# A change to a kernel

A Trainium2 kernel in Tile. Each change is traced through the code before it is run; then its result is given, and at the end why.

## The inputs

From the reference program:

~~~python
kernel_name = 'mk_adj_ffn_d2_adj_256_5bc4c6'
~~~

The reference program's inputs, by name, type and shape:

~~~text
x: float32 [128, 64, 256]
adj: float32 [128, 64, 64]
L0_gnn_epsilon: float32 []
L0_gnn_W1: float32 [256, 1024]
L0_gnn_b1: float32 [1024]
L0_gnn_rms_weight: float32 [1024]
L0_gnn_W2: float32 [1024, 256]
L0_gnn_b2: float32 [256]
L0_ffn_gate_w: float32 [64, 256]
L0_ffn_lattice_weights: float32 [64, 256, 256]
L0_ffn_out_w: float32 [256, 256]
L0_ffn_out_b: float32 [256]
L0_ffn_ln_g: float32 [256]
L0_ffn_ln_b: float32 [256]
L1_gnn_W_rel: float32 [256, 256]
L1_gnn_b_rel: float32 [256]
L1_gnn_W_root: float32 [256, 256]
L1_gnn_ln_gamma: float32 [256]
L1_gnn_ln_beta: float32 [256]
L1_ffn_Wg: float32 [256, 8]
L1_ffn_bg: float32 [8]
L1_ffn_bias: float32 [8]
L1_ffn_W1: float32 [8, 256, 512]
L1_ffn_b1: float32 [8, 512]
L1_ffn_W2: float32 [8, 512, 256]
L1_ffn_b2: float32 [8, 256]
~~~

## The kernel

This version passes the check below. Parts that the changes do not touch are left out, as marked.

~~~python
from contextlib import ExitStack
import concourse.bass as bass
import concourse.tile as tile
from concourse import mybir
from concourse.bass import ds, ts
from concourse.masks import make_identity, make_upper_triangular
from concourse._compat import with_exitstack
F32 = mybir.dt.float32
BF16 = mybir.dt.bfloat16
I32 = mybir.dt.int32
U32 = mybir.dt.uint32
ENG = mybir.EngineType
# ... lines 13 to 16 left out
PSUM = bass.MemoryType.PSUM
P = 128
def rows_of(vec, n=P):
    return bass.AP(tensor=vec.tensor, offset=vec.offset, ap=[[0, n], [1, vec.shape[0]]])
class Ops:
    def __init__(self, nc, small, ident, eps):
        self.nc, self.small, self.ident, self.eps = nc, small, ident, eps
    def std(self, out, var, eps, scale=1.0):
        self.nc.scalar.activation(out, var, AF.Sqrt, bias=self.eps[eps], scale=scale)
# ... lines 26 to 49 left out
    def rstd(self, var, eps, out=None):
        if out is None:
            out = self.small.tile([P, var.shape[1]], F32, name="rstd")
        self.nc.scalar.activation(out, var, AF.Ln, bias=self.eps[eps], scale=1.0)
        self.nc.scalar.activation(out, out, AF.Exp, scale=-0.5)
# ... lines 55 to 62 left out
    def transpose(self, pt, x):
        n = x.shape[1]
        for k in range(2):
            for t in range(n):
                self.nc.tensor.transpose(pt[:, k, ts(t, P)], x[:, t, ts(k, P)], self.ident)
def chain(blocks, make, key=None):
    key = key or make.__name__
    def advance(b, n=1):
# ... lines 71 to 73 left out
        for _ in range(n):
            if next(B[key], B) is B:
                break
    return advance
class Router:
    def __init__(self, tc, pool, small, dram, n, D, E, K, T, pg, S, epoch, name, R, likely, halves, total=None, like=None):
        nc = tc.nc
        self.tc, self.nc, self.pool, self.small = tc, nc, pool, small
        self.n, self.D, self.E, self.K, self.T, self.pg, self.S, self.name = n, D, E, K, T, pg, S, name
# ... lines 83 to 91 left out
        self.W = D + 2
        assert T == 2 and epoch == 4 and n % self.EP == 0 and S % pg == 0 and (5 * T * P <= S or S >= n)
        assert self.pages <= 4 * P and self.spare + pg < 2 ** 24
        if like is None:
# ... lines 96 to 101 left out
        self.R = R
# ... lines 103 to 105 left out
        self.total, self.each = total, (1 if total is not None else K)
# ... lines 107 to 114 left out
        if self.J > 1:
            self.nth = self.iota([P, self.J, E], [[1, self.J], [0, E]], 0, "nth")
            self.end, self.delta, self.alloc, self.none = (
                pool.tile([P, E], F32, name=name + x) for x in ("endrow", "delta", "alloc", "none"))
            self.used = pool.tile([P, 1], F32, name=name + "used")
            for t, v in ((self.delta, 0), (self.alloc, 1), (self.used, E), (self.none, 1)):
                nc.gpsimd.memset(t, float(v))
            nc.vector.tensor_scalar(self.end, self.base, float(S), None, op0=ALU.add)
        self.filler = pool.tile([P, pg // P, self.W], F32, name=name + "filler")
        nc.gpsimd.memset(self.filler, 0.0)
        fill_to = self.filler[:, :, D].bitcast(I32)
        if total is None:
            self.answer = dram.tile([n * K, D], F32, name=name + "y")
            nc.gpsimd.iota(fill_to, pattern=[[0, pg // P]], base=n * K, channel_multiplier=0)
        else:
            nc.gpsimd.iota(fill_to, pattern=[[P, pg // P]], base=n, channel_multiplier=1)
            for i in range(2):
                nc.sync.dma_start(out=total[n + i * pg:n + (i + 1) * pg, :].rearrange("(t p) d -> p t d", p=P),
                                  in_=self.filler[:, :, :D])
        self.table = dram.tile([self.spare + (pg if total is None else 2 * pg), self.W], F32, name=name + "x")
        self.taken = None
        self.fill(nc.sync, self.spare)
    def look(self, m):
# ... lines 138 to 144 stand in the diff
        v.tensor_scalar(t, self.map[:, 0, :m], float(self.spare), None, op0=ALU.subtract)
        v.tensor_mul(t, t, self.taken[:, :m])
        v.memset(self.firsts, 0.0)
        v.tensor_scalar(self.firsts[:, :m], t, float(self.spare), None, op0=ALU.add)
        self.full_pages -= m
        if self.total is not None:
            nc, pg, more = self.nc, self.pg, self.pool.tile([P, self.pg // P], I32, name=self.name + "more")
            nc.gpsimd.iota(more, pattern=[[P, pg // P]], base=self.n + pg, channel_multiplier=1)
            self.fill(nc.sync, self.spare + pg)
            with nc.allow_non_contiguous_dma(reason="a column"):
                nc.sync.dma_start(out=self.table[self.spare + pg:self.spare + 2 * pg, self.D:self.D + 1].bitcast(I32)
                                  .rearrange("(t p) d -> p (t d)", p=P), in_=more)
            self.full_pages = -(-(self.K * self.n - self.E * (2 * self.pg - 1) - m * self.pg) // (2 * self.pg)) * 2
    def look_back(self):
        self.seen = self.pool.tile([P, self.E], F32, name=self.name + "seen")
        self.nc.vector.tensor_sub(self.seen, self.run[:, 0, :], self.base)
    def iota(self, shape, pattern, m, name):
        t = self.pool.tile(shape, F32, name=self.name + name)
        i = self.small.tile([P, 320], I32, name="iota", bufs=1)[:, :t.free_size()]
        if len(shape) == 3:
            i = i.rearrange("p (a b) -> p a b", b=shape[2])
        self.nc.gpsimd.iota(i, pattern=pattern, base=0, channel_multiplier=m)
        self.nc.vector.tensor_copy(t, i)
# ... lines 168 to 170 left out
        self.run = counts.tile([P, self.T, self.E], F32, name=self.name + "run")
# ... lines 172 to 174 left out
    def alone(self, ins, group, *others):
        for g in (group, *others):
            self.tc.declare_no_dep(ins, group=self.name + g, reason="disjoint rows")
        self.tc.add_to_no_dep_group(self.name + group, ins)
    def fill(self, engine, row):
# ... lines 180 to 182 left out
        self.alone(i.ins, "fill", "send", "late", "full")
    def choosing(self, logits, B):
        nc, T, E, K, n = self.nc, self.T, self.E, self.K, self.name
# ... lines 186 to 201 left out
        if K > 2:
            marks = self.work.tile([P, T, E], BF16, name=n + "marks")
            B["marks"] = [marks]
            with nc.allow_low_precision("a token's experts differ: each sum is 0 or 1"):
# ... lines 206 to 212 left out
        v, E, S, n = self.nc.vector, self.E, float(self.S), self.name
        t, new, cum = (self.work.tile([P, E], F32, name=n + x, bufs=1) for x in ("t", "new", "cum"))
        run = lambda: self.run[:, 0, :]
# ... lines 216 to 277 left out
        nc, T, K, D, n = self.nc, self.T, self.K, self.D, self.name
# ... lines 279 to 286 left out
        D, d = self.D, b * self.T * P * self.each
# ... lines 288 to 298 left out
    def placing(self, B):
        nc, T, E, K, n = self.nc, self.T, self.E, self.K, self.name
        hot = B["hot"]
        pos, cnt = self.psum[:, 0], self.psum[:, 1]
        run = self.run
        self.run = self.counts.tile([P, T, E], F32, name=n + "run")
# ... lines 305 to 308 left out
        place = self.work.tile([P, T, E], F32, name=n + "place", bufs=1)
        nc.vector.tensor_add(place, pos, run)
        yield
        if self.J > 1:
            over = self.work.tile([P, T, E], F32, name=n + "over", bufs=1)
            nc.vector.tensor_tensor(over, place, self.end.unsqueeze(1).to_broadcast([P, T, E]), op=ALU.is_ge)
# ... lines 315 to 317 left out
            nc.vector.tensor_add(place, place, over)
            yield
        prod = self.work.tile([P, T, K, E], F32, name=n + "prod", bufs=1)
        nc.vector.tensor_mul(prod, hot.rearrange("p t e k -> p t k e"), place.unsqueeze(2).to_broadcast([P, T, K, E]))
# ... lines 322 to 328 left out
    def send(self, row, xs, late, ranks=None, tiles=None):
        groups = ("late", "send") if late else ("send", "late")
# ... lines 331 to 336 left out
    def reply(self, i, x, y):
        d = self.nc.gpsimd.indirect_dma_start(
            out=self.answer[:, :],
            out_offset=bass.IndirectOffsetOnAxis(ap=x[:, self.D:self.D + 1].bitcast(I32), axis=0),
            in_=y, in_offset=None, bounds_check=self.n * self.K - 1, oob_is_err=False)
        self.alone(d.ins, "reply")
        if i >= self.R * self.E:
            self.tc.add_to_no_dep_group(self.name + "last", d.ins)
# ... lines 345 to 351 left out
    def page_table(self, scratch):
# ... lines 353 to 355 left out
        def small(shape, _):
# ... lines 357 to 361 left out
        run, cnt = self.run[:, 0, :], small([E], "cnt")
# ... lines 363 to 379 left out
        if self.taken is not None:
            v.tensor_sub(full, full, self.taken)
        v.tensor_scalar(first, full, float(self.R), None, op0=ALU.min)
# ... lines 383 to 386 left out
        if self.halves:
            ends, upto = small([E], "ends"), small([E], "upto")
            count = small([1], "count")
            v.scalar_tensor_tensor(ends, left, 0.0, part, op0=ALU.is_gt, op1=ALU.subtract)
            v.tensor_tensor_scan(upto, ends, self.zero[:, :E], 0.0, op0=ALU.add, op1=ALU.add)
            v.scalar_tensor_tensor(count, upto[:, E - 1:E], float(self.likely_pages - self.likely_halves),
                                   cum[:, V - 1:V], op0=ALU.add, op1=ALU.max)
        if self.seen is None:
            v.tensor_copy(self.total_pages, count)
        else:
            far = small([1], "far")
            v.scalar_tensor_tensor(cnt, first, -float(pg), self.seen, op0=ALU.mult, op1=ALU.add)
            if self.taken is not None:
# ... lines 400 to 404 left out
        kind, two, three, exp, nth, row, no = (
            small([4], x) for x in ("pkind", "ptwo", "pthree", "pexp", "pnth", "prow", "pno"))
# ... lines 407 to 419 left out
        v.scalar_tensor_tensor(nth, two, float(self.R), nth, op0=ALU.mult, op1=ALU.add)
# ... lines 421 to 424 left out
        if self.taken is not None:
# ... lines 426 to 436 left out
        v.tensor_scalar(no, kind, float(V), None, op0=ALU.is_lt)
# ... lines 438 to 452 left out
    def page_lists(self, scratch):
# ... lines 454 to 461 left out
        run, cnt, full, left, big, half, two, one, row = self.run[:, 0, :], *(small(E) for _ in range(8))
# ... lines 463 to 476 left out
        exp, nth, no = (small(4) for _ in range(3))
        most = small(1)
        for m, (num, step) in enumerate(((two, 2 * pg), (one, pg), (half, 0))):
# ... lines 480 to 482 left out
            elif m == 1:
# ... lines 484 to 511 left out
    def fill_end(self, e, engine, issuer):
        if e % 4 == 0:
            _, self.ends = self.nc.values_load_multi_w_load_instructions(
                self.last[0:1, e:e + 4], engines=[engine], min_val=0, max_val=self.spare - self.pg,
                skip_runtime_bounds_check_because="the rows of an expert end in its chunk")
        self.fill(issuer, self.ends[e % 4])
    def load(self, what, i, engine):
        top = (self.spare, self.E - 1)[what % 2]
        _, v = self.nc.values_load_multi_w_load_instructions(
# ... lines 521 to 523 left out
    def needed(self, n):
        _, (v,) = self.nc.values_load_multi_w_load_instructions(
# ... lines 526 to 528 left out
    def load_first(self, e, engine):
        _, v = self.nc.values_load_multi_w_load_instructions(
            self.firsts[0:1, e:e + 4], engines=[engine], min_val=0, max_val=self.spare,
            skip_runtime_bounds_check_because="a first page, or that of zeros")
        return v
    def fetch_first(self, row, out):
        d = self.nc.sync.dma_start(out=out, in_=self.table[ds(row, self.pg), :].rearrange("(t p) d -> p t d", p=P))
        self.tc.declare_no_dep(d.ins, group=self.name + "late", reason="full pages get no rows")
    def fetch_rows(self, row, out, n):
        self.nc.sync.dma_start(out=out, in_=self.table[ds(row, n), :].rearrange("(t p) d -> p t d", p=min(n, P)))
    def fetch(self, i, row, out, n=None):
        d = self.nc.sync.dma_start(out=out, in_=self.table[ds(row, n or self.pg), :].rearrange("(t p) d -> p t d", p=P))
        if i < self.full_pages:
            self.tc.declare_no_dep(d.ins, group=self.name + "fill", reason="full pages have no filler rows")
            self.tc.add_to_no_dep_group(self.name + "full", d.ins)
def staggered(n, stages, first=0):
    for s in range(first + min(lag for lag, _ in stages), n + max(lag for lag, _ in stages)):
        for lag, f in stages:
            if first <= s - lag < n:
                f(s - lag)
@with_exitstack
def two_layer_gnn_moe_kernel(ctx: ExitStack, tc: tile.TileContext, a: dict, out: bass.AP):
    nc = tc.nc
    x_in, adjT = a["x"], a["adjT"]
    N, D = x_in.shape
    G = adjT.shape[1]
    assert D == 2 * P and 2 * G == P
    KD = D // P
    T = 2
    C = T * P
    NB = N // C
    E0 = a["L0_ffn_lattice_weights"].shape[0]
    H0 = a["L0_gnn_W1"].shape[1]
# ... lines 562 to 568 stand in the diff
    FOLD = 2
    LOOK = 20
    KF = F1 // P
    ctx.enter_context(tc.manual_schedule(engines={ENG.PE, ENG.DVE, ENG.Activation}))
    const = ctx.enter_context(tc.tile_pool(name="const", bufs=1))
    small = ctx.enter_context(tc.tile_pool(name="small", bufs=3))
    counts = ctx.enter_context(tc.tile_pool(name="counts", bufs=3))
    dram = ctx.enter_context(tc.tile_pool(name="dram", bufs=1, space=bass.MemoryType.DRAM))
    ident = const.tile([P, P], F32, name="ident")
    make_identity(nc, ident)
    eps = {}
    for i, v in enumerate((1e-5, 1e-6, 1e-10)):
        eps[v] = const.tile([P, 1], F32, name=f"eps{i}")
        nc.gpsimd.memset(eps[v], v)
    ops = Ops(nc, small, ident, eps)
    def load_rows(pool, name, engine=nc.scalar):
        t = pool.tile([P, a[name].shape[0]], F32, name="r_" + name)
        engine.dma_start(out=t, in_=rows_of(a[name]))
        return t
    def load_columns(pool, name, engine=nc.scalar):
        t = pool.tile([P, a[name].shape[0] // P], F32, name="c_" + name)
        with nc.allow_non_contiguous_dma(reason="small vector"):
            engine.dma_start(out=t, in_=a[name].rearrange("(c p) -> p c", p=P))
        return t
    def load_matrix(pool, name, engine=nc.scalar):
        t = pool.tile([P, a[name].shape[0] // P, a[name].shape[1]], F32, name="m_" + name)
        engine.dma_start(out=t, in_=a[name].rearrange("(k p) f -> p k f", p=P))
        return t
    def row_parts(rest, name):
        part = small.tile([P, D], BF16, name="part", bufs=1)
        out = const.tile([P, D], BF16, name="p_" + name)
# ... lines 600 to 610 left out
    def clear_adjacency(pool, engine):
        for i in range(4):
            at = pool.tile([P, T, P], F32, name=f"at{i}")
            engine.memset(at, 0.0)
            adjacency.append(at)
    def load_adjacency(b):
        at = adjacency[b % 4 - 4]
        for g in range(2):
            nc.sync.dma_start(out=at[g * G:(g + 1) * G, :, g * G:(g + 1) * G],
                              in_=adjT[2 * b * T + g:2 * (b + 1) * T:2].rearrange("t m n -> m t n"))
        return at
    x1_dram = [dram.tile([C, D], F32, name=f"x1_{b}") for b in range(NB)]
    rs1 = const.tile([P, NB, T], F32, name="rs1")
    W = D + 2
    lat_pool = tc.tile_pool(name="lat", bufs=1)
    lat = lat_pool.__enter__().tile([P, E0, KD, D], F32, name="lat")
    lat_w = a["L0_ffn_lattice_weights"].rearrange("e (k p) d -> p e k d", p=P)
    EB = 4
    free = [E0]
    def borrowed():
        free[0] -= EB
        return lat[:, free[0]:free[0] + EB].rearrange("p e k d -> p (e k d)").rearrange("p (c n) -> p c n", n=C)
    w1_view = borrowed()
    w2_view = borrowed()
    hTs = [borrowed(), borrowed()]
    sq = borrowed()
    pair = borrowed()
# ... lines 638 to 643 stand in the diff
        clear_adjacency(c0, nc.gpsimd)
        mean = c0.tile([P, P], F32, name="mean")
        nc.gpsimd.memset(mean, 1.0 / H0)
        route = pmix.tile([P, 2, T, E0], F32, name="route")
        rms_p = pmix.tile([P, C + T * E0], F32, name="rms_p")
        rms_b, pg = rms_p[:, :C], rms_p[:, C:].rearrange("p (t e) -> p t e", e=E0)
        blocks = [dict() for _ in range(NB)]
        def load0(b):
            B = blocks[b]
            B["x"] = x = x_view[:, b % 4 * T:(b % 4 + 1) * T, :]
            nc.sync.dma_start(out=x, in_=by_tile(x_in[ts(b, C), :]))
            B["at"] = load_adjacency(b)
        load0(0)
        epsilon = c0.tile([P, 1], F32, name="epsilon")
        nc.scalar.dma_start(out=epsilon, in_=rows_of(a["L0_gnn_epsilon"]))
        eye = c0.tile([P, P], F32, name="eye")
        nc.scalar.preload_act_table_set("natural_log_exp_and_others")
        w1 = w1_view.rearrange("p c n -> p (c n)").rearrange("p (k f) -> p k f", k=KD)
        nc.sync.dma_start(out=w1, in_=a["L0_gnn_W1"].rearrange("(k p) f -> p k f", p=P))
        b1 = load_columns(c0, "L0_gnn_b1")
        load0(1)
        w2 = w2_view
        late = {}
        def load_late(b):
            if b == 0:
                late["L0_gnn_b2"] = load_rows(c0, "L0_gnn_b2", nc.sync)
                late["rms_w"] = load_columns(c0, "L0_gnn_rms_weight", nc.sync)
                nc.sync.dma_start(out=w2, in_=a["L0_gnn_W2"].rearrange("(k p) f -> p k f", p=P))
                late["gate_wT"] = load_matrix(c0, "L0_ffn_gate_wT", nc.sync)
                for name in ("L0_ffn_out_b", "L1_gnn_b_rel"):
                    late[name] = load_rows(c0, name, nc.sync)
        def split_late(b):
            if b < 3:
                name = ("L0_gnn_b2", "L0_ffn_out_b", "L1_gnn_b_rel")[b]
                late[name] = row_parts(late[name], name)
        def norm_a(b):
            B = blocks[b]
            B["mv"] = ops.stats(B["x"])
        def norm_n(b):
            yield from ops.gathering(blocks[b]["x"], blocks[b], "mv")
# ... lines 684 to 686 left out
        def norm_s(b):
            blocks[b]["rs"] = ops.rstd(blocks[b]["mv"][:, :, 1], 1e-5)
# ... lines 689 to 696 left out
        def aggregate(b):
            B = blocks[b]
            pa = psum.tile([P, KD, C], F32, name="ps")
            for k in range(KD):
                for t in range(T):
                    nc.tensor.matmul(pa[:, k, ts(t, P)], lhsT=B["xn"][:, t, ts(k, P)], rhs=B["at"][:, t, :],
                                     start=True, stop=True)
            B["aggT"] = aggT = pair[:, 4 + b % 2 * KD:4 + (b % 2 + 1) * KD, :]
            nc.scalar.copy(aggT, pa)
        def hidden(b, j):
            B = blocks[b]
            B["ph", j] = ph = ph_pool.tile([P, 2, C], F32, name="ph")
            for c in range(2):
                for k in range(KD):
                    nc.tensor.matmul(ph[:, c, :], lhsT=w1[:, k, ts(2 * j + c, P)], rhs=B["aggT"][:, k, :],
                                     start=(k == 0), stop=(k == KD - 1))
            for c in range(2):
                nc.scalar.activation(sq[:, 2 * j + c, :], ph[:, c, :], AF.Square,
                                     bias=b1[:, 2 * j + c:2 * j + c + 1], scale=1.0)
# ... lines 716 to 721 left out
        def rms(b):
            nc.tensor.matmul(rms_b, lhsT=mean, rhs=sq[:, 0, :], start=True, stop=True)
            blocks[b]["rms"] = ops.rstd(rms_b, 1e-6, work.tile([P, C], F32, name="rms", bufs=1))
            nc.scalar.preload_act_table_set("silu_and_others")
        def scale(b):
            B = blocks[b]
            B["hT"] = hT = hTs[b % 2]
            for c in range(KH):
                nc.vector.scalar_tensor_tensor(hT[:, c, :], B["ph", c // 2][:, c % 2, :], b1[:, c:c + 1], B["rms"],
                                               op0=ALU.add, op1=ALU.mult)
                nc.scalar.activation(hT[:, c, :], hT[:, c, :], AF.Silu, scale=late["rms_w"][:, c:c + 1])
# ... lines 733 to 735 left out
        def project(b, t, lo, hi):
            B = blocks[b]
            if t == 0 and lo == 0:
                B["po"] = psum.tile([P, T, D], F32, name="ps")
                nc.tensor.matmul(B["po"], lhsT=r0.ones, rhs=late["L0_gnn_b2"], start=True, stop=False)
            for c in range(lo, hi):
                nc.tensor.matmul(B["po"][:, t, :], lhsT=B["hT"][:, c, ts(t, P)], rhs=w2[:, c, :],
                                 start=False, stop=(t == T - 1 and c == KH - 1))
        def residual_a(b):
# ... lines 745 to 748 left out
            yield from ops.gathering(x1, B, "mv1")
        def residual_s(b):
            ops.rstd(blocks[b]["mv1"][:, :, 1], 1e-5, rs1[:, b, :])
        def residual_b(b):
# ... lines 753 to 756 left out
            B["xs"] = xs = work.tile([P, T, K0, W], F32, name="xs", bufs=3)
            for t in range(T):
                nc.scalar.activation(xs[:, t, :, :D], x1[:, t, :].unsqueeze(1).to_broadcast([P, K0, D]),
                                     AF.Identity, bias=nm[:, t:t + 1], scale=rs[:, t:t + 1])
            nc.sync.dma_start(out=by_tile(x1_dram[b]), in_=x1)
        def turn(b):
            B = blocks[b]
            pt = psum.tile([P, KD, C], F32, name="ps")
            ops.transpose(pt, B["xs"][:, :, 0, :])
            B["xn1T"] = xn1T = work.tile([P, KD, C], F32, name="xn1T", bufs=1)
            nc.scalar.copy(xn1T, pt)
        def gate(b):
            B = blocks[b]
            for t in range(T):
                for k in range(KD):
                    nc.tensor.matmul(pg[:, t, :], lhsT=B["xn1T"][:, k, ts(t, P)], rhs=late["gate_wT"][:, k, :],
                                     start=(k == 0), stop=(k == KD - 1))
        def choose(b):
            yield from r0.choosing(pg, blocks[b])
        def weigh(b):
            B = blocks[b]
            B["w"] = r0.weigh(b, B["top"], B["xs"])
        def count(b):
            r0.count(blocks[b]["marks"])
        def normalize(b):
            yield from r0.normalize(*blocks[b]["w"])
        def slots(b):
            yield from r0.placing(blocks[b])
        def place(b):
            send(b, 0)
            if b == READY - 1:
                r0.look_back()
            if b == LOOK:
                r0.look(EARLY)
        def send(b, k):
            B = blocks[b]
            r0.release(k, *B["w"], B["xs"])
            r0.send(B["row"], B["xs"], b > LOOK, (k,))
        def load_lattice(b):
            n = free[0] // 16
# ... lines 797 to 802 stand in the diff
        norm_e(0)
        for _ in norm_b(0):
# ... lines 805 to 811 stand in the diff
        r0.begin(counts, work, route)
        H, R, Q, V, S, Y = (chain(blocks, f) for f in (choose, residual_a, square_sum, normalize, slots, scale))
        M, X = (rest(chain(blocks, f)) for f in (norm_n, norm_b))
        L, U = (chain(blocks, lambda b, half=half: r0.keep_books(b, half), ("books", half)) for half in range(2))
        staggered(NB, (
            (0, lambda b: hidden(b, 0)),
            (0, lambda b: hidden(b, 1)),
            (2, R),
            (-2, lambda b: load0(b) if b > 1 else None),
            (3, H),
            (2, R),
            (3, H),
            (2, R),
            (3, H),
            (2, R),
            (3, H),
            (2, R),
            (2, residual_s),
            (3, weigh),
            (-1, M),
            (3, H),
            (-1, M),
            (4, lambda b: send(b, 2)),
            (3, L),
            (-1, M),
            (3, L),
            (-1, M),
            (-1, rest(norm_s)),
            (3, H),
            (0, lambda b: hidden(b, 2)),
            (0, lambda b: hidden(b, 3)),
            (2, residual_b),
            (3, L),
            (-1, rest(norm_e)),
            (3, L),
            (4, lambda b: send(b, 3)),
            (3, H),
            (3, L),
            (-1, X),
            (3, U),
# ... lines 852 to 857 stand in the diff
            (3, V),
            (3, U),
# ... lines 860 to 866 stand in the diff
            (2, turn),
            (3, S),
            (0, Q),
            (3, S),
            (0, Q),
            (4, lambda b: send(b, 5)),
            (0, rms),
            (3, S),
            (3, S),
            (3, S),
            (3, S),
# ... lines 878 to 883 stand in the diff
            (3, S),
            (0, Y),
            (3, place),
            (0, Y),
            (0, Y),
            (0, Y),
            (0, Y),
# ... lines 891 to 914 stand in the diff
            r0.fetch_first(late["row"][e % 4], early[e // 2][:, e % 2:e % 2 + 1, :])
        def flip_early(j):
            pt = pt_pool.tile([P, KD, C], F32, name="pt")
            for q in range(2):
                for k in range(KD):
                    nc.tensor.transpose(pt[:, k, ts(q, P)], early[j][:, q, ts(k, P)], ident)
            xTs[j] = xT = et.tile([P, KD, C], F32, name="pxT")
            nc.scalar.copy(xT, pt)
        def apply_early(j):
            py = py_pool.tile([P, 2, D], F32, name="py")
            for q in range(2):
                for k in range(KD):
                    nc.tensor.matmul(py[:, q, :], lhsT=xTs[j][:, k, ts(q, P)], rhs=lat[:, 2 * j + q, k, :],
                                     start=(k == 0), stop=(k == KD - 1))
            for q in range(2):
# ... lines 930 to 938 stand in the diff
        npair = (r0.pages + 1) // 2
# ... lines 940 to 946 stand in the diff
            if 8 <= j < 14:
                name, v = (("ln_g", "L0_ffn_ln_g"), ("ln_b", "L0_ffn_ln_b"), ("gamma", "L1_gnn_ln_gamma"),
                           ("beta", "L1_gnn_ln_beta"), ("bg", "L1_ffn_bg"), ("gbias", "L1_ffn_bias"))[j - 8]
                with nc.allow_non_contiguous_dma(reason="small vector"):
                    nc.scalar.dma_start(out=over[name], in_=a[v].rearrange("(c p) -> p c", p=P) if j in (10, 11)
                                        else rows_of(a[v]))
            if j == 18:
                nc.vector.tensor_add(over["bg"], over["bg"], over["gbias"])
        def fetch(j):
# ... lines 956 to 962 stand in the diff
                    q, h = i // 2, i % 2 * P // 2
                    r0.fetch_rows(regs["row"][i], px[h:h + P // 2, q:q + 1, :], P // 2)
# ... lines 965 to 971 stand in the diff
            Q = pairs[j]
            pt = pt_pool.tile([P, KD, C], F32, name="pt")
            n = Q["n"]
            for q in range(n):
# ... lines 976 to 987 stand in the diff
                    nc.scalar.copy(xT[:, :, 3 * h * P // 2:3 * h * P // 2 + P // 2],
                                   pt[:, :, q * P + h * P // 2:q * P + h * P // 2 + P // 2])
        def apply(j):
# ... lines 991 to 997 stand in the diff
            for q in range(n):
                for h in range(parts):
                    e = regs["e"][2 * q + h if parts == 2 else (2 * j + q) % 4]
                    for k in range(KD):
                        nc.tensor.matmul(py[:, q, :], lhsT=xT[q][:, k, ts(h, P)] if parts == 2 else xT[:, k, ts(q, P)],
                                         rhs=lat[:, ds(e, 1), k, :].rearrange("p o d -> p (o d)"),
                                         start=(h + k == 0), stop=(h == parts - 1 and k == KD - 1))
            for q in range(n):
                nc.vector.tensor_scalar(px[:, q, :D], py[:, q, :], px[:, q, D + 1:D + 2], None, op0=ALU.mult)
                r0.reply(2 * j + q, px[:, q, :], px[:, q, :D])
        stages = ((-12, fetch), (0, apply),
                  (-2, lambda j: flip(j) if j < 4 or j >= npair else None),
                  (-3, lambda j: flip(j) if 4 <= j < npair else None))
        def run(order, *more):
            order = tuple(order)
            staggered(len(order), [*((lag, lambda n, f=f: f(order[n])) for lag, f in stages), *more])
        usual = r0.likely_pages // 2
        likely = (r0.likely_pages + E0 // 8) // 4 * 2
        ends = npair + r0.likely_halves // 4
        mixed = []
        for j in range(usual):
            mixed.append(j)
            if (usual - 1 - j) % 4 == 0 and (usual - 1 - j) // 4 < ends - npair:
                mixed.append(ends - 1 - (usual - 1 - j) // 4)
        run(mixed, (0, load_vectors))
        wait = const.tile([1, 4], F32, name="wait")
        with tc.If(r0.needed(2 * usual)):
            run((*range(usual, likely), *range(ends, len(pairs))))
            with tc.If(r0.needed(2 * likely)):
                run(range(likely, npair))
                nc.sync.dma_start(out=wait, in_=r0.answer[0:1, 0:4])
    lat_pool.__exit__(None, None, None)
    keep = ctx.enter_context(tc.tile_pool(name="keep", bufs=1, side="right", reuse_waits="tile"))
    fw1 = a["L1_ffn_W1b1"]
    F1W = fw1.shape[2]
    fw2 = keep.tile([P, E1, KF, D], F32, name="fw2")
    wx = ctx.enter_context(tc.tile_pool(name="wx1", bufs=2, side="right", reuse_waits="tile"))
    PG = 2 * P
    ND, NS, NH = N // P // 2, 2 * E1, E1
    lists = dict(double=(0, 0, 2 * ND), single=(2, 2 * ND, NS), half=(4, 2 * ND + NS, NH))
    pages = {i: dict(n=2) for i in range(-FIRST, 2 * ND + NS)}
    pages.update({2 * ND + NS + i: dict(n=1) for i in range(NH)})
    regs = {}
    def listed(i):
        for m, (what, first, n) in enumerate(lists.values()):
            if i < first + n:
                i = i - first if m else i // 2
                return what, i, i % 4 == 0 or i == r1.likely[m]
    def load1(i, e):
        Q = pages[i]
        Q["w"] = w = wx.tile([P, F1W], F32, name="pw", bufs=3)
        nc.sync.dma_start(out=w, in_=fw1[ds(e, 1)].rearrange("o p f -> p (o f)"))
        Q["b2"] = b2 = wx.tile([P, D], F32, name="pb2", bufs=4)
        nc.sync.dma_start(out=b2, in_=a["L1_ffn_b2"][ds(e, 1), :].to_broadcast([P, D]))
    def fetch1(i):
        Q = pages[i]
# ... lines 1054 to 1057 left out
        if what == 0:
            Q["x4"] = wx.tile([P, 4, W], F32, name="px4", bufs=3)
            Q["x"] = Q["x4"][:, :2, :]
        else:
            Q["x"] = wx.tile([P, 2, W], F32, name="px", bufs=4)
        if i < 0:
            if i == -FIRST:
                regs["first"] = r1.load_first(0, ENG.SP)
            r1.fetch_first(regs["first"][i + FIRST], Q["x"])
            load1(i, i + FIRST)
            return
        if new:
            regs["row", what], regs["esp", what] = r1.load(what, m, ENG.SP), r1.load(what + 1, m, ENG.SP)
# ... lines 1071 to 1076 left out
    def flip1(i):
        Q = pages[i]
        pt, n = Q["pt"](0), Q["n"]
        ops.transpose(pt, Q["x"][:, :n, :])
        Q["xT"] = xT = wx.tile([P, KD, PG], F32, name="pxT")
        nc.scalar.copy(xT[:, :, :n * P], pt[:, :, :n * P])
    def products(i, c0):
        Q = pages[i]
        m = Q["n"] * P
        for c in range(c0, c0 + Q["group"]):
            Q["up", c] = Q["ph"](c)
        for c in range(c0, c0 + Q["group"]):
            for k in range(KD):
                nc.tensor.matmul(Q["up", c][:, :m], lhsT=Q["w"][:, k * F1 + c * P:k * F1 + (c + 1) * P],
                                 rhs=Q["xT"][:, k, :m], start=(k == 0), stop=(k == KD - 1))
    def bend(i, c0):
        Q = pages[i]
        m = Q["n"] * P
        if c0 == 0:
            Q["hid"] = wx.tile([P, KF, PG], F32, name="phid")
        for c in range(c0, c0 + Q["group"]):
            nc.scalar.activation(Q["hid"][:, c, :m], Q["up", c][:, :m], AF.Relu,
                                 bias=Q["w"][:, KD * F1 + c:KD * F1 + c + 1], scale=1.0)
# ... lines 1100 to 1103 left out
    def down(i, e, tiles=(0, 1)):
        Q = pages[i]
        tiles = tiles[:Q["n"]]
        if 0 in tiles:
            Q["py"] = Q["py"](0)
        py = Q["py"]
        for t in tiles:
            for c in range(KF):
                nc.tensor.matmul(py[:, t, :], lhsT=Q["hid"][:, c, ts(t, P)],
                                 rhs=fw2[:, ds(e, 1), c, :].rearrange("p o d -> p (o d)"),
                                 start=(c == 0), stop=(c == KF - 1))
    def share(i):
        Q = pages[i]
        n = Q["n"]
        Q["p"] = p = wx.tile([P, 2], F32, name="p")
# ... lines 1119 to 1122 left out
    def gather(i):
        Q = pages[i]
        y, n = Q["x"], Q["n"]
        nc.vector.tensor_add(y[:, :n, :D], Q["py"][:, :n, :], Q["b2"].unsqueeze(1).to_broadcast([P, n, D]))
    def weight(i):
        Q = pages[i]
# ... lines 1129 to 1132 left out
        Q = pages[i]
        for t in range(Q["n"]):
            r1.add(i // 2 * 2 if 0 <= i < 2 * ND else i, Q["x"][:, t, :], Q["x"][:, t, :D])
    with tc.tile_pool(name="c3", bufs=1, reuse_waits="tile") as c3, \
            tc.tile_pool(name="work3", bufs=2, reuse_waits="tile") as work, \
            tc.tile_pool(name="ps3", bufs=3, space=PSUM, reuse_waits="tile") as psum, \
            tc.tile_pool(name="po3", bufs=1, space=PSUM, reuse_waits="tile") as po_pool, \
            tc.tile_pool(name="pm3", bufs=1, space=PSUM, reuse_waits="tile") as pmix:
# ... lines 1141 to 1146 left out
        blocks = [dict() for _ in range(NB)]
        pg = pmix.tile([P, T, E1], F32, name="pg")
        r1.begin(counts, work, pmix.tile([P, 2, T, E1], F32, name="pos"))
        def load_y(b):
            B = blocks[b]
            B["y"] = y = work.tile([P, T, K0, D], F32, name="y", bufs=4)
            for t in range(T):
                d = nc.sync.dma_start(out=y[:, t],
                                      in_=r0.answer[ts(b * T + t, P * K0), :].rearrange("(p k) d -> p k d", k=K0))
# ... lines 1156 to 1167 left out
        def mixture(b):
            B = blocks[b]
            pt = psum.tile([P, KD, C], F32, name="ps")
            for t in range(T):
                for k in range(KD):
                    for i in range(B["n"]):
                        nc.tensor.matmul(pt[:, k, ts(t, P)], lhsT=B["y"][:, t, i, ts(k, P)], rhs=ident,
                                         start=(i == 0), stop=(i == B["n"] - 1), is_transpose=True)
            B["accT"] = accT = work.tile([P, KD, C], F32, name="accT")
            nc.scalar.copy(accT, pt)
        def out_proj(b):
            B = blocks[b]
            B["pp"] = pp = po_pool.tile([P, T, D], F32, name="po")
            nc.tensor.matmul(pp, lhsT=r1.ones, rhs=late["L0_ffn_out_b"], start=True, stop=False)
            for t in range(T):
                for k in range(KD):
                    nc.tensor.matmul(pp[:, t, :], lhsT=B["accT"][:, k, ts(t, P)], rhs=out_wT[:, k, :],
                                     start=False, stop=(t == T - 1 and k == KD - 1))
        def fold(b):
            B = blocks[b]
            B["n"] = K0
            if b >= WHOLE:
                B["n"] = n = K0 - FOLD
                y = B["y"]
                nc.vector.tensor_add(y[:, :, :FOLD], y[:, :, :FOLD], y[:, :, n:])
        def output(b):
# ... lines 1194 to 1199 left out
            yield from ops.gathering(h, B, "mvh")
            mv = B["mvh"]
            rs = ops.spread(mv)
# ... lines 1203 to 1214 left out
            yield from ops.gathering(x2, B, "mv2")
            mv = B["mv2"]
            std = small.tile([P, 2, T], F32, name="std2")
            ops.std(std[:, 0, :], mv[:, :, 1], 1e-5)
            ops.std(std[:, 1, :], mv[:, :, 1], 1e-10, 1.0 + 1e-5)
# ... lines 1220 to 1230 left out
            for t in range(T):
                nc.scalar.activation(hn[:, t, :], x2[:, t, :], AF.Identity, bias=nms[:, 1, t:t + 1],
                                     scale=both[:, 1, t:t + 1])
            B["s"] = sm = work.tile([P, T, D], F32, name="s", bufs=3)
            for t in range(T):
                nc.scalar.activation(sm[:, t, :], x2[:, t, :], AF.Identity, bias=nms[:, 0, t:t + 1],
                                     scale=both[:, 0, t:t + 1])
# ... lines 1238 to 1241 left out
        def flip_h(b):
            B = blocks[b]
            pt = psum.tile([P, KD, C], F32, name="ps")
            ops.transpose(pt, B["hn"])
            B["hT"] = hT = work.tile([P, KD, C], F32, name="hT", bufs=1)
            for k in range(KD):
                nc.scalar.activation(hT[:, k, :], pt[:, k, :], AF.Identity, bias=beta[:, k:k + 1], scale=gamma[:, k:k + 1])
        def neighbours(b):
            B = blocks[b]
            pz = po_pool.tile([P, T, D], F32, name="pz")
            for t in range(T):
                for k in range(KD):
                    nc.tensor.matmul(pz[:, t, :], lhsT=B["hT"][:, k, ts(t, P)], rhs=w_rel[:, k, :],
                                     start=(k == 0), stop=(k == KD - 1))
            B["z"] = z = work.tile([P, T, D], F32, name="z", bufs=1)
            nc.scalar.copy(z, pz)
        def convolve_a(b):
            B = blocks[b]
            B["pc"] = pc = po_pool.tile([P, T, D], F32, name="pc")
            nc.tensor.matmul(pc, lhsT=r1.ones, rhs=late["L1_gnn_b_rel"], start=True, stop=False)
            for t in range(T):
                for k in range(KD):
                    nc.tensor.matmul(pc[:, t, :], lhsT=B["hT"][:, k, ts(t, P)], rhs=w_root[:, k, :],
# ... lines 1265 to 1270 left out
        def residual(b):
# ... lines 1272 to 1274 left out
            nc.sync.dma_start(out=by_tile(out[ts(b, C), :]), in_=x3)
            yield
            yield from ops.gathering(x3, B, "mv3")
            std = ops.spread(B["mv3"])
# ... lines 1279 to 1285 left out
            B["xs"] = xs = work.tile([P, T, 2, W], F32, name="xs", bufs=4)
            for t in range(T):
                nc.scalar.activation(xs[:, t, :, :D], x3[:, t, :].unsqueeze(1).to_broadcast([P, 2, D]),
                                     AF.Identity, bias=nm[:, t:t + 1], scale=rs[:, t:t + 1])
            yield
        def flip3(b):
            pt = psum.tile([P, KD, C], F32, name="ps")
            ops.transpose(pt, blocks[b]["xs"][:, :, 0, :])
            blocks[b]["xn3T"] = xT = work.tile([P, KD, C], F32, name="xn3T", bufs=1)
            nc.scalar.copy(xT, pt)
        def gate1(b):
            B = blocks[b]
            for t in range(T):
                for k in range(KD):
                    nc.tensor.matmul(pg[:, t, :], lhsT=B["xn3T"][:, k, ts(t, P)], rhs=wg[:, k, :],
# ... lines 1301 to 1316 left out
        def place1(b):
            for i in range(4 if b >= NB - 2 else 1):
                send1(b, i)
            if b == NB // 2:
                r1.look(FIRST)
        def send1(b, i):
# ... lines 1323 to 1325 left out
            r1.send(B["row"], B["xs"], b > NB // 2, (k,), (t,))
        A, H, R, S = (chain(blocks, f) for f in (output, choice, residual, slots))
        def places_of(i):
            def half(c):
                if c % 2 == 0:
                    pages[i]["two"] = (po_pool.tile([P, T, D], F32, name="po") if c % 4 == 2 else
                                       psum.tile([P, KD, C], F32, name="ps"))
                return pages[i]["two"][:, c % 2, :]
            pages[i].update(pt=lambda c: psum.tile([P, KD, C], F32, name="ps"), ph=half, group=2,
                            py=lambda c: po_pool.tile([P, T, D], F32, name=("pz", "pc")[i % 2]))
        def ahead(*work):
            def do(b):
                for n, f in work:
                    if n == b - NB:
# ... lines 1340 to 1343 left out
        in_order = tc.manual_schedule(engines={ENG.SP})
        in_order.__enter__()
        usual = NB - 2
        staggered(NB, (
# ... lines 1348 to 1350 left out
            (1, lambda b: flip_h(b) if b >= usual else None),
# ... lines 1352 to 1361 left out
            (4, lambda b: send1(b, 1) if b < NB - 2 else None),
# ... lines 1363 to 1371 left out
            (1, lambda b: flip_h(b) if b < usual else None),
# ... lines 1373 to 1384 left out
            (4, lambda b: send1(b, 2) if b < NB - 2 else None),
# ... lines 1386 to 1394 left out
            (4, lambda b: send1(b, 3) if b < NB - 2 else None),
# ... lines 1396 to 1430 left out
    with tc.tile_pool(name="pt4", bufs=2, space=PSUM, reuse_waits="tile") as pt_pool, \
            tc.tile_pool(name="ph4", bufs=4, space=PSUM, reuse_waits="tile") as ph_pool, \
            tc.tile_pool(name="py4", bufs=2, space=PSUM, reuse_waits="tile") as py_pool:
        def places_in(i):
            pages[i].update(group=1, pt=lambda c: pt_pool.tile([P, KD, PG], F32, name="pt"),
                            ph=lambda c: ph_pool.tile([P, PG], F32, name="ph"),
                            py=lambda c: py_pool.tile([P, 2, D], F32, name="py"))
        def finish(i):
            if i >= 0:
                what, m, new = listed(i)
                if i < E1:
                    r1.fill_end(i, ENG.Activation, nc.scalar)
                if new and not (what == 0 and i % 2):
                    regs["e", what] = r1.load(what + 1, m, ENG.PE)
# ... lines 1445 to 1455 left out
        def run(order):
            order = tuple(order)
            staggered(len(order), [(lag, lambda n, f=f: f(order[n]))
# ... lines 1459 to 1463 left out
        order = [*range(-2, 0), *span("double", 0, doubles)]
# ... lines 1465 to 1469 left out
def kernel(**inputs):
# ... lines 1471 to 1474 left out
    B, G, D = host["x"].shape
    host["x"] = host["x"].reshape(B * G, D)
    host["adjT"] = host.pop("adj").transpose(0, 2, 1)
    host["L0_gnn_epsilon"] = host["L0_gnn_epsilon"].reshape(1)
    host["L0_ffn_gate_wT"] = host.pop("L0_ffn_gate_w").T
    host["L0_ffn_out_wT"] = host.pop("L0_ffn_out_w").T
    w1, b1 = host.pop("L1_ffn_W1"), host.pop("L1_ffn_b1")
    E, _, F = w1.shape
# ... lines 1483 to 1496 left out
~~~

## The check

Each version is built for the chip and then run in the instruction-level simulator with its race detector on. The run must end, and the outputs must be finite and agree with the reference within bounds. A version can fail by a data race, a semaphore race, a deadlock, NaN or inf, wrong values, a read of memory that it has not written, or a refusal by the build. The simulator fills memory that was never written with NaN and refuses most reads of bytes that still belong to an earlier tile. Tile gives a tile its slot at its first write; tiles of one tag take their slots in the order in which the code first writes them, while other ready work may be reordered; a deadlock over slots is found when the kernel is built.

## Change 1, to the kernel above

~~~diff
--- before.py
+++ after.py
@@ -138,7 +138,7 @@
         v = self.nc.vector
         self.taken = self.pool.tile([P, self.E], F32, name=self.name + "taken")
         self.firsts = self.pool.tile([P, -(-m // 4) * 4], I32, name=self.name + "firsts")
-        t = self.small.tile([P, m], F32, name=self.name + "look")
+        t = self.small.tile([P, m], F32, name=self.name + "look", bufs=1)
         v.memset(self.taken, 0.0)
         v.tensor_sub(t, self.run[:, 0, :m], self.base[:, :m])
         v.tensor_scalar(self.taken[:, :m], t, float(self.pg), None, op0=ALU.is_ge)
@@ -562,7 +562,9 @@
     KH = H0 // P
     K0 = 6
     E1, F1, _ = a["L1_ffn_W2"].shape
-    EARLY = 12
+    EARLY = 24
+    HELD = 12
+    SPACE = 18880
     READY = 12
     WHOLE = 8
     FIRST = 4
@@ -638,6 +640,7 @@
     x_view = borrowed()
     with tc.tile_pool(name="c0", bufs=1) as c0, \
             tc.tile_pool(name="work0", bufs=2) as work, \
+            tc.tile_pool(name="held0", bufs=1) as held_pool, \
             tc.tile_pool(name="ph0", bufs=4, space=PSUM) as ph_pool, \
             tc.tile_pool(name="ps0", bufs=2, space=PSUM) as psum, \
             tc.tile_pool(name="pm0", bufs=1, space=PSUM) as pmix:
@@ -797,6 +800,39 @@
             if 8 <= b < 24:
                 nc.vector.memset(lat[:1, (b - 8) * n, 0, :1], 0.0)
                 nc.sync.dma_start(out=lat[:, (b - 8) * n:(b - 7) * n], in_=lat_w[:, (b - 8) * n:(b - 7) * n])
+        held, turned, made = {}, {}, {}
+        def fetch_held(b):
+            if LOOK + 2 <= b < LOOK + 2 + HELD // 4:
+                e = 4 * (b - LOOK - 2)
+                rows = r0.load_first(e, ENG.SP)
+                for i in range(4):
+                    j, q = (e + i) // 2, i % 2
+                    if q == 0:
+                        held[j] = held_pool.tile([P, 2, W], F32, name=f"held{j}")
+                    r0.fetch_first(rows[i], held[j][:, q:q + 1, :])
+        def flip_held(j):
+            pt = ph_pool.tile([P, KD, C], F32, name="ph")
+            ops.transpose(pt, held[j])
+            turned[j] = lat[:, free[0] - 4 + j % 4]
+            nc.scalar.copy(turned[j], pt)
+        def apply_held(j):
+            made[j] = py = ph_pool.tile([P, 2, D], F32, name="ph")
+            for q in range(2):
+                for k in range(KD):
+                    nc.tensor.matmul(py[:, q, :], lhsT=turned[j][:, k, ts(q, P)], rhs=lat[:, 2 * j + q, k, :],
+                                     start=(k == 0), stop=(k == KD - 1))
+        def scale_held(j):
+            for q in range(2):
+                x = held[j][:, q, :]
+                nc.scalar.activation(x[:, :D], made[j][:, q, :], AF.Identity, scale=x[:, D + 1:D + 2])
+        def work_held(place):
+            calls = {("a", 0): "f0 f1 m0 m1", ("d", 0): "s0 s1 f2 f3 m2", ("b", 1): "m3 s2", ("c", 1): "s3 f4 f5 m4",
+                     ("d", 1): "s4 m5", ("a", 2): "s5"}
+            kinds = dict(f=flip_held, m=apply_held, s=scale_held)
+            def run_calls(b):
+                for c in calls.get((place, b - NB + 4), "").split():
+                    kinds[c[0]](int(c[1:]))
+            return 4, run_calls
         norm_a(0)
         norm_s(0)
         nc.vector.tensor_scalar(eye, ident, epsilon, None, op0=ALU.mult)
@@ -805,7 +841,7 @@
             pass
         aggregate(0)
         rest = lambda f: lambda b: f(b) if b else None
-        r0 = Router(tc, const, small, dram, N, D, E0, K0, T, P, 14 * P, 4, "r0", 5, ((K0 * N // P - EARLY) // 4 * 4 + 4, E0 // 2 - 4), True)
+        r0 = Router(tc, const, small, dram, N, D, E0, K0, T, P, 14 * P, 4, "r0", 5, (K0 * N // P - EARLY + 2, E0 // 2 - 4), True)
         r1 = Router(tc, const, small, dram, N, D, E1, 2, T, 2 * P, N, 4, "r1", 1,
                     (N // P // 2 - E1 // 2, E1 // 4, E1 - 1), True, total=out, like=r0)
         assert W == r0.W
@@ -852,6 +888,7 @@
             (-1, X),
             (0, split_late),
             (1, lambda b: project(b, 0, 0, 4)),
+            work_held("a"),
             (3, U),
             (4, lambda b: send(b, 4)),
             (3, U),
@@ -860,7 +897,9 @@
             (3, V),
             (3, U),
             (0, Q),
+            work_held("b"),
             (3, count),
+            work_held("c"),
             (-1, rest(aggregate)),
             (-1, load_late),
             (1, lambda b: project(b, 0, 4, KH)),
@@ -878,6 +917,7 @@
             (3, S),
             (1, lambda b: project(b, 1, 0, KH)),
             (2, gate),
+            work_held("d"),
             (0, Y),
             (3, S),
             (0, Y),
@@ -891,24 +931,28 @@
             (3, lambda b: send(b, 1)),
             (0, Y),
             (1, load_lattice),
+            (3, fetch_held),
         ))
+        for j in range(HELD // 2):
+            for q in range(2):
+                r0.reply(0, held[j][:, q, :], held[j][:, q, :D])
         r0.page_table(sq.rearrange("p c n -> p (c n)"))
         n = free[0] // 16
-        nc.sync.dma_start(out=lat[:, 16 * n:free[0]], in_=lat_w[:, 16 * n:free[0]])
-        for i in (0, 5, 2, 3, 1, 6, 4):
-            e = E0 - EB * (i + 1)
+        for i in (0, 5, 2, 3, 1, 6, None, 4):
+            e = 16 * n if i is None else E0 - EB * (i + 1)
             nc.sync.dma_start(out=lat[:, e:e + EB], in_=lat_w[:, e:e + EB])
-    with tc.tile_pool(name="e0", bufs=1, reuse_waits="tile") as ex, \
-            tc.tile_pool(name="e1", bufs=4, side="right", reuse_waits="tile") as et, \
+    with tc.tile_pool(name="e1", bufs=4, reuse_waits="tile") as et, \
+            tc.tile_pool(name="e0", bufs=1, reuse_waits="tile") as ex, \
             tc.tile_pool(name="ept", bufs=4, space=PSUM, reuse_waits="tile") as pt_pool, \
             tc.tile_pool(name="epy", bufs=4, space=PSUM, reuse_waits="tile") as py_pool:
-        early = {}
-        for j in (0, 3, 2, 1, None, 4, 5):
-            if j is None:
-                ex.tile([P, 1008], F32, name="space")
-            else:
-                early[j] = ex.tile([P, 2, W], F32, name=f"early{j}")
-        xTs = {}
+        early, xTs = {}, {}
+        def take_early(j):
+            if HELD == 2 * j:
+                ex.tile([P, SPACE // 4], F32, name="space")
+                late["early"] = ex.tile([P, (EARLY - HELD) // 2, 2, W], F32, name="early")
+            early[j] = late["early"][:, j - HELD // 2]
+        for j in range(HELD // 2, EARLY // 2):
+            take_early(j)
         def fetch_early(e):
             if e % 4 == 0:
                 late["row"] = r0.load_first(e, ENG.SP)
@@ -930,9 +974,9 @@
                 px = early[j][:, q, :]
                 nc.vector.tensor_scalar(px[:, :D], py[:, q, :], px[:, D + 1:D + 2], None, op0=ALU.mult)
                 r0.reply(0, px, px[:, :D])
-        for e in range(EARLY):
+        for e in range(HELD, EARLY):
             fetch_early(e)
-        staggered(EARLY // 2, ((-2, flip_early), (0, apply_early)))
+        staggered(EARLY // 2, ((-2, flip_early), (0, apply_early)), HELD // 2)
     with tc.tile_pool(name="wx0", bufs=3, reuse_waits="tile") as wx, \
             tc.tile_pool(name="pt1", bufs=4, space=PSUM, reuse_waits="tile") as pt_pool, \
             tc.tile_pool(name="py1", bufs=4, space=PSUM, reuse_waits="tile") as py_pool:
@@ -940,7 +984,11 @@
         pairs = [dict(n=min(2, r0.pages - 2 * j), parts=1) for j in range(npair)]
         pairs += [dict(n=2, parts=2) for j in range(E0 // 4)]
         regs = {}
-        ring = [wx.tile([P, KD, C], F32, name="pxT", bufs=5)]
+        ring = [wx.tile([P, KD, C], F32, name="pxT", bufs=4)]
+        RINGS = (9, "pxa"), (16, "pxb"), (7, "pxc")
+        rows_of_pair = {n: [wx.tile([P, 2, W], F32, name=n, bufs=m)] for m, n in (RINGS[0], RINGS[2], RINGS[1])}
+        place = [(n, m) for m, n in RINGS for _ in range(m)]
+        asked = [0]
         over = dict(ln_g=r0.map.rearrange("p j e -> p (j e)")[:, :D], ln_b=r0.nth.rearrange("p j e -> p (j e)")[:, :D],
                     gamma=r0.end[:, :KD], beta=r0.delta[:, :KD], bg=r0.alloc[:, :E1], gbias=r0.none[:, :E1])
         def load_vectors(j):
@@ -956,7 +1004,9 @@
             Q = pairs[j]
             if j % 2 == 0 and 12 <= j < 12 + 2 * E0:
                 r0.fill_end((j - 12) // 2, ENG.SP, nc.sync)
-            Q["px"] = px = wx.tile([P, 2, W], F32, name="px", bufs=31)
+            n, m = place[asked[0] % len(place)]
+            asked[0] += 1
+            Q["px"] = px = rows_of_pair[n].pop() if rows_of_pair[n] else wx.tile([P, 2, W], F32, name=n, bufs=m)
             if j >= npair:
                 regs["row"] = r0.load(2, 4 * (j - npair), ENG.SP)
                 for i in range(4):
@@ -965,7 +1015,7 @@
                 return
             for q in range(Q["n"]):
                 i = 2 * j + q
-                if i % 4 == 0:
+                if i % 4 == 0 or i == 2 * usual:
                     regs["row"] = r0.load(0, i, ENG.SP)
                 r0.fetch(i, regs["row"][i % 4], px[:, q:q + 1, :])
         def flip(j):
@@ -976,12 +1026,12 @@
                 for k in range(KD):
                     nc.tensor.transpose(pt[:, k, ts(q, P)], Q["px"][:, q, ts(k, P)], ident)
             if Q["parts"] == 1:
-                Q["xT"] = xT = ring.pop() if ring else wx.tile([P, KD, C], F32, name="pxT", bufs=5)
+                Q["xT"] = xT = ring.pop() if ring else wx.tile([P, KD, C], F32, name="pxT", bufs=4)
                 nc.scalar.copy(xT[:, :, :n * P], pt[:, :, :n * P])
                 return
             Q["xT"] = []
             for q in range(n):
-                xT = wx.tile([P, KD, C], F32, name="pxT", bufs=5)
+                xT = wx.tile([P, KD, C], F32, name="pxT", bufs=4)
                 Q["xT"].append(xT)
                 nc.vector.memset(xT[:, :, P // 2:P + P // 2], 0.0)
                 for h in (0, 1):
@@ -991,7 +1041,7 @@
             Q = pairs[j]
             if Q["parts"] == 2:
                 regs["e"] = r0.load(3, 4 * (j - npair), ENG.PE)
-            elif j % 2 == 0:
+            elif j % 2 == 0 or j == usual:
                 regs["e"] = r0.load(1, 2 * j, ENG.PE)
             py = py_pool.tile([P, 2, D], F32, name="py")
             px, xT, n, parts = Q["px"], Q["xT"], Q["n"], Q["parts"]
~~~

### Trace

1. The hunks, in order.
- `look`: tag `look` gets `bufs=1`.
- Constants: `EARLY` 12 to 24, with new `HELD = 12` and `SPACE = 18880`.
- A new pool `held0`.
- New functions `fetch_held`, `flip_held`, `apply_held`, `scale_held`, `work_held`. They use tag `ph` in PSUM and `lat[:, free[0] - 4 + j % 4]`.
- `likely` of `r0`: the first entry becomes `K0 * N // P - EARLY + 2`.
- The schedule gains five entries.
- Replies for the held pages are issued after the schedule.
- The lattice tail load moves to the `None` position.
- `e0`/`e1` swap, and the early tiles become slices of one tile.
- The main expert phase: tag `px` is split into rings of 9, 16 and 7, `pxT` gets 4 buffers, and there are reload tests for `i == 2 * usual` and `j == usual`.

2. `look`: `t` has its last read in `look`, which is called once per router (`r0` at `b == LOOK`). One buffer serves one tile. This closes.

3. Is `lat[:, free[0] - 4 + j % 4]` free when `flip_held` writes it? `borrowed()` runs seven times with `EB = 4`, so `free[0] = E0 - 28`. The loop's offsets fit `E0 = 64`, giving `free[0] = 36`, `n = 2`, and `load_lattice` filling 0 to 31. The turned tiles lie in 32 to 35. The old load of `16 * n:free[0]` is now entry `None`, `e = 32`, of the list after the schedule. It writes after the reads of `turned`, a tracked dependency on one tile. `held` pair 5 needs lattice 10 and 11, loaded long before. The finding is clean.

4. Can the `ph` tiles deadlock or collide? `work_held` has lag 4 and acts from b = NB-4, which is trip s = NB. The last `hidden` is at s = NB-1, and `Y` of that block reads its four tiles in the same trip. The calls run `f0 f1 m0 m1`, then `s0 s1 f2 f3 m2`, then `m3 s2`, and so on. At most four tiles are live: f2, f3, m2 follow the release of f0, f1, m0, m1, and m3 follows the copies of f2 and f3. Each tile is [P, 2, 256] fp32, 2 KiB, one bank. Each matmul writes 256 columns of one tile, and each q group has its own start. The Trainium skill's PSUM page states that `first_mm` clears the bits and not the data of the bank. Here the q = 0 group ends before q = 1 starts, so no partial sum is lost.

5. Are the held rows present? `place(20)` calls `look` at s = 23, `send(20, 5)` comes at s = 24, and `fetch_held` with lag 3 and b = 22 comes at s = 25. It reads `firsts[0:1, 0:4]`, then 4 and 8. `fetch_first` is independent of group `late` only. The sends up to `LOOK` go in group `send` and stay ordered. `scale_held` reads column D + 1, fetched with the row, and writes :D. The replies follow s5 at s = NB+2. This closes.

6. Early pages: `range(12, 24)` fetches pairs 6 to 11. The buffer holds six pairs, index `j - 6`, 0 to 5. `staggered(12, ..., 6)` runs j from 6 to 11. The indices agree. The placement of `SPACE` against the freed pools rests on unprinted pool bytes; Tile orders reuse through `reuse_waits`, so no fault shows.

7. The rings: `place` lists 9 + 16 + 7 = 32 entries. `rows_of_pair` holds one preallocated tile per name, popped on first use, and the rest are made in ring order. A tag's tile returns after 32 fetches, and the pipeline holds about 12 pairs. No slot cycle appears.

8. `likely`: N // P is even, so `K0 * N // P` is a multiple of 12. With N // P = 64 it is 384, and 384 - 24 + 2 = 362, which is 2 modulo 4. Then `usual = r0.likely_pages // 2 = 181`, odd. The old value was 376, `usual` 188, even. The added tests `i == 2 * usual` and `j == usual` match an odd `usual`: 362 % 4 = 2, so the first pair of the `If` loads its own registers.

9. Does an odd `usual` disturb `mixed`? The loop appends j, and after it a half pair when `(usual - 1 - j) % 4 == 0` and the quotient is below `ends - npair = 28 // 4 = 7`.
- Old, 187 - j: half pairs follow j = 163, 167, ..., 187, all odd. The next j is even, so i = 2j is a multiple of 4 and reloads.
- New, 180 - j: half pairs follow j = 156, 160, ..., 180, all even. The next j is 157, 161, ..., 177, odd.

10. Tested on `fetch(157)` right after the half pair. The half branch did `regs["row"] = r0.load(2, 4 * (j - npair), ENG.SP)` and returned. In `fetch(157)`, i is 314 and 315, with i % 4 equal to 2 and 3. Neither is 0, and neither is 362, so there is no reload. `regs["row"][2]` and `[3]` are then rows of the half list. The rows that `fetch(156)` loaded for 312 to 315 have been replaced under the same key.

11. `apply(157)` shows the same: the half pair did `regs["e"] = r0.load(3, ...)`, and 157 is neither even nor `usual`. It uses `regs["e"][2]` and `[3]` of the half list. Both lookups take the same half pages again, so arithmetic is consistent but the pages at list places 314 and 315 are never fetched. This repeats for 161, 165, 169, 173 and 177, about twelve pages.

12. Do those places hold real pages? There are 384 pages' worth of rows, 24 taken early, and the remainders above half a page bring the full list to roughly 360. Places 314 to 355 are therefore mostly real. `apply` is the only printed writer of their replies, so the rows of `answer` for those tokens are never written. `load_y` reads all of `r0.answer`, where the simulator holds NaN.

13. Could a race be met first? The repeated half pages write the same `answer` rows twice through `reply`, in a group declared independent. That is possible as a report, though the repeated values are equal. The missing rows are certain once the list is that long. Lines inside `Router` that set `likely_pages` are left out, but the new `2 * usual` tests make sense only for an odd `usual`.

14. Weighing: the held pages, the lattice tail and the rings hold up. The stale `regs` after a half pair is met on every schedule, leaving `answer` rows unwritten. NaN on the way is the forecast, with a race on duplicate replies or wrong values behind it.

Verdict before the run: it produces NaN or inf (chance of passing: 12 in 100).

### Result

The version failed with a data race.

~~~text
RaceCondition: Single-core race (core 0)
WRITE(r0y_220) without proper synchronization with prior op WRITE(r0y_220) that updates DMASW3_49 to 1456, but this WRITE only waited on DMASW3_49 >= 1440. Both are SDMA packets (numbered per (queue, engine) ring, over the whole run, in the order their producers registered them): prior is packet #723 on SWDGE queue 0 (qPoolDynamic) engine 0; current is packet #724 on SWDGE queue 0 (qPoolDynamic) engine 0: same ring (engine 0), but no packet from #723 up to (not including) #724 carries DMB or WB, and a bit on the later packet itself orders nothing before it. Remedy: DMB or WB on the earlier pac [cut]
Prior Instruction I-12667 :  PL DMACopy wait:S[DVE_49]>=2235 out=[dt.float32@r0y_220_set:[[256, 49152], [1, 256]]] in=[dt.float32@pxc_12225_set+258:[[516, 128], [1, 256]], dt.int32@pxc_12225_set+514:[[516, 128], [1, 1]], R[Pool_val_49151_12665]] queue=qPoolDynamic mode=Copy oob_is_err=False cce_op=AluOpType.bypass single_packet=False ant_dge_precooked=False  update:S[DMASW3_49]+=16
Current Instruction I-12686 :  PL DMACopy wait:S[DVE_49]>=2236 out=[dt.float32@r0y_220_set:[[256, 49152], [1, 256]]] in=[dt.float32@pxc_12259_set:[[516, 128], [1, 256]], dt.int32@pxc_12259_set+256:[[516, 128], [1, 1]], R[Pool_val_49151_12684]] queue=qPoolDynamic mode=Copy oob_is_err=False cce_op=AluOpType.bypass single_packet=False ant_dge_precooked=False  update:S[DMASW4_49]+=16
~~~

## Trying a fix

Steps 9, 10 and 13 found this. `pxc_12225_set+258` is the half pair's q = 1; `pxc_12259_set` is pair 157's q = 0, fetched through stale `regs["row"][2]`. DVE waits 2235 and 2236 are adjacent. Half pairs must follow odd pairs, which keeps `likely` and register lifetimes.

~~~diff
--- before.py
+++ after.py
@@ -1068,6 +1068,6 @@
         for j in range(usual):
             mixed.append(j)
-            if (usual - 1 - j) % 4 == 0 and (usual - 1 - j) // 4 < ends - npair:
-                mixed.append(ends - 1 - (usual - 1 - j) // 4)
+            if (usual // 2 * 2 - 1 - j) % 4 == 0 and (usual // 2 * 2 - 1 - j) // 4 < ends - npair:
+                mixed.append(ends - 1 - (usual // 2 * 2 - 1 - j) // 4)
         run(mixed, (0, load_vectors))
         wait = const.tile([1, 4], F32, name="wait")
~~~

With `usual` 181, the seven half pairs follow 155, 159, ..., 179. The next pair is even, so `fetch` and `apply` both reload, and every full page is visited once. Pair 180 gives remainder 3 and adds nothing. Tile counts stay the same. The remaining risk is the load at place 362, indexed by 362 % 4 = 2: it needs the left-out lines of `load` to align down. Another hidden fault is also possible, but a pass is more likely. Chance of passing: 77 in 100.

The patched version passed the check.

The run confirms that moving the half pairs ends the overlap; the patched version was not run on a chip. It cures the fault and adds no ordering. "Half pairs must follow odd pairs" is too strong: separate register keys would also serve. The forecast guessed at `load`'s left-out lines, and the pass does not show that the `If` at 362 was entered. If `load` does not align down, `i == 2 * usual` and `j == usual` need mending.

## Why change 1 failed

The rule is that scatters declared independent as disjoint rows must be disjoint: `alone(d.ins, "reply")` removes their ordering. Before the change, an even `usual` put each half pair after an odd j, so the next pair reloaded. The patch changes nothing for an even `usual`, so its pass shows that it was odd.

A chip would be harmed (not run). The Trainium skill's DMA page states that a shared queue or engine does not order two DMAs and only a wait on the first one's semaphore does, though shared rows likely carry equal data. The real harm is that the code never fetches the replaced entries, so any tokens there get no reply.

The trace in hindsight. Steps 8 to 11 found the cause. Step 13 saw the race but underrated it: "That is possible as a report, though the repeated values are equal", and step 14 put NaN first. Equal data does not soften a race, and missing rows are not met sooner. `reply` runs inside `apply` of this phase, while `load_y` reads `answer` only in the next phase, so the overlapping writes come first.

Step 11 says the same half pages are taken "again, so arithmetic is consistent". `fetch` reads a full page of P rows from each start, while the half pair read `P // 2`, so the extra rows may belong elsewhere. Step 12 calls places 314 to 355 "mostly real" from an estimate, and step 13 makes the missing rows certain only "once the list is that long", so that was no ground for step 14 to put NaN first.

To carry over. When a change alters the parity of a count that interleaves two page lists sharing one register set, check each reload condition on the entry after every switch. If a page is then taken twice, test its scatters, declared independent as disjoint rows, for a race before any later read of missing rows.
